# A change to a kernel

A Trainium2 kernel in raw Bass. Each change is traced through the code before it is run; then its result is given, and at the end why.

## The inputs

The reference program's inputs, by name, type and shape:

~~~text
x: float32 [16, 128, 1024]
ctx_4096: float32 [16, 128, 1024]
g_xattn: float32 [2]
g_ffn: float32 [2]
L0_xattn_Wq: float32 [1024, 1024]
L0_xattn_bq: float32 [1024]
L0_xattn_Wk: float32 [1024, 1024]
L0_xattn_bk: float32 [1024]
L0_xattn_Wv: float32 [1024, 1024]
L0_xattn_bv: float32 [1024]
L0_xattn_interference: float32 [16, 4, 4]
L0_xattn_amp: float32 [1]
L0_xattn_Wo: float32 [1024, 1024]
L0_xattn_bo: float32 [1024]
L0_ffn_W: float32 [1024, 1024]
L0_ffn_bias: float32 [1024]
L0_ffn_A: float32 [16, 16, 1024]
L0_ffn_Bf: float32 [16, 1024, 16]
L0_ffn_coeffs: float32 [16]
L0_ffn_scales: float32 [16]
L1_xattn_Wq: float32 [128, 128]
L1_xattn_bq: float32 [128]
L1_xattn_Wk: float32 [128, 128]
L1_xattn_bk: float32 [128]
L1_xattn_Wv: float32 [128, 128]
L1_xattn_bv: float32 [128]
L1_xattn_Wo: float32 [128, 128]
L1_xattn_bo: float32 [128]
L1_ffn_weight: float32 [1024, 1024]
L1_ffn_bias: float32 [1024]
L1_ffn_centroids: float32 [64, 1024]
L1_ffn_assignments: int32 [1024]
~~~

## The kernel

This version passes the check below. Parts that the changes do not touch are left out, as marked.

~~~python
from contextlib import ExitStack
import numpy as np
import concourse.bass as bass
from concourse import mybir
F32 = mybir.dt.float32
F32R = mybir.dt.float32r
BF16 = mybir.dt.bfloat16
I32 = mybir.dt.int32
ALU = mybir.AluOpType
ACT = mybir.ActivationFunctionType
X = mybir.AxisListType.X
P = 128
B = 16
D = 1024
NC = D // P
# ... lines 16 to 21 left out
WIN, PADL = 16, 8
KEYS = 64
QT = KEYS - WIN + 1
NT1 = -(-D // QT)
DPAD = 1048
NCL = 64
QS = 0.25
RAW = 4
START = 32
# ... lines 31 to 37 left out
class Stage(ExitStack):
    def __init__(self, nc):
        super().__init__()
        self.nc, self.sems = nc, []
        self.callback(self.clear)
    def clear(self):
        self.nc.clear_and_free_semaphores(self.sems)
        self.nc.all_engine_barrier()
def scope(nc, ctx):
    def sb(name, shape, dt=F32):
        return ctx.enter_context(nc.sbuf_tensor(name, shape, dt))
    def ps(name, shape, dt=F32):
        return ctx.enter_context(nc.psum_tensor(name, shape, dt))
    def sem(name):
# ... lines 52 to 57 stand in the diff
class FoldedWeight:
    def __init__(self, nc, ctx, e, name, src, raw, banks, scale=1.0):
        sb, ps, sem = scope(nc, ctx)
        self.e, self.rows, self.scale = e, src.rearrange("(o p) c -> o p c", p=P), scale
        self.hi = sb(f"{name}_hi", [P, NC, D], F32R)
        self.lo = sb(f"{name}_lo", [P, NC, D], F32R)
        self.raw, self.banks = raw, banks
        self.loaded = [sem(f"{name}_loaded{k}") for k in range(raw.shape[1])]
        self.folded = sem(f"{name}_folded")
        self.hi_done = sem(f"{name}_hi_done")
        self.lo_done = sem(f"{name}_lo_done")
    def load(self, sp, r):
# ... lines 70 to 72 left out
        sp.dma_start(self.raw[:, r % slots, :], self.rows[r]).then_inc(self.loaded[r % slots], 16)
    def fold(self, pe, r):
        slots, depth = self.raw.shape[1], len(self.banks)
        pe.wait_ge(self.loaded[r % slots], 16 * (r // slots + 1))
        if r >= depth:
            pe.wait_ge(self.lo_done, r - depth + 1)
# ... lines 79 to 87 left out
    def split_hi(self, act, r):
        act.wait_ge(self.folded, r + 1)
        for h in range(2):
            v, hi, _ = self._views(r, h)
            a = act.activation(hi, v, ACT.Copy, scale=self.scale)
        a.then_inc(self.hi_done, 1)
    def split_lo(self, dve, r):
        dve.wait_ge(self.hi_done, r + 1)
        for h in range(2):
            v, hi, lo = self._views(r, h)
            a = dve.scalar_tensor_tensor(lo, v, self.scale, hi.bitcast(F32), ALU.mult, ALU.subtract)
        a.then_inc(self.lo_done, 1)
    def ready(self, pe):
        pe.wait_ge(self.lo_done, NC)
class LowRankWeight:
    def __init__(self, nc, ctx, e, name, src, raw, banks):
        sb, ps, sem = scope(nc, ctx)
        self.e, self.rows, self.raw, self.banks = e, src.rearrange("(o p) c -> o p c", p=P), raw, banks
        self.hi = sb(f"{name}_hi", [P, NC, D], F32R)
        self.lo = sb(f"{name}_lo", [P, NC, D], F32R)
        self.loaded = [sem(f"{name}_loaded{r}") for r in range(NC)]
# ... lines 109 to 115 stand in the diff
        if r > 1:
            pe.wait_ge(self.summed, r - 1)
        for h in range(2):
            for n in range(2):
                m = pe.matmul(self.banks[:, 2 * (r % 2) + h, :], self.e.lr_a[:, n, r * P:(r + 1) * P],
                              self.e.lr_b[:, n, h * 512:(h + 1) * 512], start=n == 0, stop=n == 1)
        m.then_inc(self.lr, 1)
    def add(self, dve, r):
        row = self.raw[:, r, :].rearrange("p (a b) -> p a b", a=2)
        dve.wait_ge(self.loaded[r], 16)
        dve.wait_ge(self.lr, r + 1)
        dve.tensor_tensor(row, self.banks[:, 2 * (r % 2):2 * (r % 2) + 2, :], row, ALU.add).then_inc(self.summed, 1)
# ... lines 128 to 139 stand in the diff
    for j, c in enumerate(chunks):
        for i, (x, y) in enumerate(terms):
            m = pe.matmul(out, a(x, c), b(y, c), start=(i + j == 0), stop=(len(terms) * j + i == n - 1))
    return m
class Norm:
    def __init__(self, nc, ctx, name):
        sb, ps, sem = scope(nc, ctx)
# ... lines 147 to 150 left out
        self.power = sb(f"{name}_power", [P, 1])
        self.mark = sb(f"{name}_mark", [P, 1])
        self.step = sem(f"{name}_step")
        self.root = sem(f"{name}_root")
    def start(self, pool):
        pool.memset(self.power[:], -0.5).then_inc(self.root, 1)
        pool.wait_ge(self.root, 1)
    def pool(self, pool, turns, of=2):
# ... lines 159 to 166 left out
    def run(self, dve, t, k, src, dst):
# ... lines 168 to 171 left out
        dve.memset(self.mark[:], 0.0)
# ... lines 173 to 176 left out
        return dve.tensor_scalar(dst, src, self.mv[:, k, 0:1], self.rstd[:, k:k + 1], ALU.subtract, ALU.mult)
def project_q(nc, e):
    G = B // 2
    with Stage(nc) as ctx:
        sb, ps, sem = scope(nc, ctx)
# ... lines 182 to 199 stand in the diff
        bias_mm = sem("su_bias_mm"); biased = sem("su_biased"); gated = sem("su_gated")
        unit_set = sem("su_unit_set"); unit_out = sem("su_unit_out")
        block = ctx.enter_context(nc.Block())
        by_batch = lambda a: a.rearrange("p (b t) -> p b t", b=2)
        rep = lambda a: a.partition_broadcast(P)
        @block.sync
        def _(sp):
            begin(sp, *q_out)
# ... lines 208 to 214 left out
            def store(g, s, i):
                sp.wait_ge(qlo, done(NC * g + NC - 1))
                for b in range(2):
                    for part in range(2):
                        sp.dma_start(e.q0[2 * g + b][:, part, :],
                                     out[1 - part][:, s, b].rearrange("p o t -> p (o t)").bitcast(F32)
                                     ).then_inc(q_out[s], 16)
# ... lines 222 to 224 left out
            load(1, 1, 0)
            sp.wait_ge(unit_set, 1)
# ... lines 227 to 234 stand in the diff
            ln.pool(pool, G)
        @block.vector
        def _(dve):
# ... lines 238 to 248 left out
            dve.wait_ge(bias_in, 48)
# ... lines 250 to 270 left out
            def outputs(g, s, first):
                for o in range(first, first + NC // 2):
                    dve.wait_ge(qhi, done(NC * g + o))
                    dve.scalar_tensor_tensor(out[1][:, s, :, o, :], by_batch(qb[:, o % 4, 0:2 * P]),
                                             e.bqf[:, o:o + 1], out[0][:, s, :, o, :].bitcast(F32),
                                             ALU.add, ALU.subtract).then_inc(qlo, 1)
# ... lines 277 to 285 left out
        def _(act):
# ... lines 287 to 289 left out
            for dst, src in ((bqk[:, 0, :], e.i["bq0"]), (bqk[:, 1, :], e.i["bk0"]), (bv[:], e.i["bv0"])):
                act.dma_start(dst, src).then_inc(bias_in, 16)
# ... lines 292 to 306 left out
            def outputs(g, s, i, first):
                if first == 0:
                    act.wait_ge(q_out[s], 64 * i + START)
# ... lines 310 to 316 left out
        def _(pe):
# ... lines 318 to 342 left out
            def product(g, s, first):
                pe.wait_ge(xlo, done(2 * g + 1))
                for o in range(first, first + NC // 2):
                    pe.wait_ge(qlo, free(NC * g + o, 4))
                    three_passes(pe, qb[:, o % 4, 0:2 * P],
                                 lambda x, c: (w.hi, w.lo)[x][:, c, o * P:(o + 1) * P],
                                 lambda y, c: xt[y][:, s, c, :], range(NC)).then_inc(mm, 1)
            staggered(pe, G, 2, [(0, lambda g, s, i: product(g, s, 0)), (1, turn),
                                 (0, lambda g, s, i: product(g, s, NC // 2))], between=weights)
def project_kv(nc, e):
    G = B // 2
    with Stage(nc) as ctx:
        sb, ps, sem = scope(nc, ctx)
        raw = sb("kv_raw", [P, RAW, D])
        vout = raw[:, 0:2, :]
        cin = sb("kv_cin", [P, NC, 2 * P])
        ct = [sb("kv_ct_hi", [P, 2, NC, 2 * P], F32R), sb("kv_ct_lo", [P, 2, NC, 2 * P], F32R)]
        banks = ps("kv_banks", [P, 8, 512])
        kb, vb = banks[:, 0:4, :], banks[:, 4:8, :]
        wk = FoldedWeight(nc, ctx, e, "wk", e.i["Wk0"], raw, [banks[:, 2 * k:2 * k + 2, :] for k in range(4)])
        wv = FoldedWeight(nc, ctx, e, "wv", e.i["Wv0"], raw[:, 0:2, :], [vb[:, 0:2, :], vb[:, 2:4, :]])
        k_lo = sb("kv_k_lo", [P, 2, NC, P], F32R)
# ... lines 365 to 371 stand in the diff
            with eng.Fori(0, (G - 2) // 2) as i:
# ... lines 373 to 375 left out
            outputs(G - 1, 1)
        by_batch = lambda a: a.rearrange("p (b t) -> p b t", b=2)
        @block.sync
        def _(sp):
            begin(sp, k_out, *v_out)
# ... lines 381 to 383 left out
            def store_k(g, s, i):
                sp.wait_ge(klo, done(NC * g + NC - 1))
                for b in range(2):
                    for j, r in K_ROWS:
                        src = (k_lo, k_hi)[j % 2][4 * r.start:4 * r.stop, b].rearrange("p o t -> p (o t)")
                        sp.dma_start(e.k0[2 * g + b][r, j, :], src.bitcast(F32)).then_inc(k_out, 16)
            def store_v(g, s, i):
                for k in range(2):
                    sp.wait_ge(vdone, 2 * (2 * g + k) + 2 + START)
                    sp.dma_start(e.v0[2 * g + k], vout[:, k, :]).then_inc(v_out[k], 16)
# ... lines 394 to 400 left out
                wv.load(sp, r)
# ... lines 402 to 409 stand in the diff
            def inputs(g, s):
                dve.wait_ge(chi, done(g))
                dve.tensor_tensor(ct[1][:, s], cin[:], ct[0][:, s].bitcast(F32), ALU.subtract).then_inc(clo, 1)
            def keys_out(g, s, o):
                dve.wait_ge(khi, done(NC * g + o))
                dve.scalar_tensor_tensor(k_lo[:, :, o, :], by_batch(kb[:, o % 4, 0:2 * P]), e.bkf[:, o:o + 1],
                                         k_hi[:, :, o, :].bitcast(F32), ALU.add, ALU.subtract).then_inc(klo, 1)
            def values_out(g, s):
                for k in range(2):
                    dve.wait_ge(v_out[k], 16 * g + START)
# ... lines 420 to 439 left out
        def _(act):
            begin(act, chi, khi)
            def inputs(g, s):
                act.wait_ge(c_in, 16 * g + 16)
                act.wait_ge(vmm, 4 * g - 4 + START)
# ... lines 445 to 449 left out
            def outputs(g, s):
                act.wait_ge(k_out, 160 * g + START)
# ... lines 452 to 464 left out
        def _(pe):
# ... lines 466 to 482 left out
            def product(g, s):
                pe.wait_ge(clo, done(g))
                for o in range(NC):
                    keys(g, s, o)
                values(g, s)
# ... lines 488 to 497 left out
def staggered(eng, units, per_loop, stages, between=None, at=0, started=(), opening=None):
# ... lines 499 to 516 left out
    with eng.Fori(0, turns - 1) as i:
# ... lines 518 to 521 left out
def ffn0_project1(nc, e):
    with Stage(nc) as ctx:
# ... lines 524 to 546 stand in the diff
        @block.sync
        def _(sp):
            begin(sp, *x_out, *v_out, *qk_out[0], *qk_out[1])
# ... lines 550 to 555 left out
            def store_x2(t, s, i):
                sp.wait_ge(summed, done(2 * t + 1))
                sp.dma_start(e.x2[t], x2[:, s % 2, :]).then_inc(x_out[s % 2], 16)
            def store_qk(j, dram):
                def store(t, s, i):
                    sp.wait_ge(qk_done[j], done(t))
                    sp.dma_start(dram[t], qk[j][:, s % 2, :]).then_inc(qk_out[j][s % 2], 16)
                return store
# ... lines 564 to 569 stand in the diff
            sp.dma_start(biasb[:], e.i["bf0"].partition_broadcast(P)).then_inc(bias_in, 16)
            for r in range(2, RAW):
# ... lines 572 to 574 left out
                w.load(sp, r)
            for dst, src in ((wt[:], e.i["WT1"]), (b[:], e.i["b1"]), (bvb[:], e.i["bv1"].partition_broadcast(P))):
# ... lines 577 to 591 stand in the diff
            ln2.start(pool)
            root = lambda t, s, i: ln1.pool_tile(pool, t, s % 2)
            root(0, 0, 0)
# ... lines 595 to 601 stand in the diff
        @block.vector
        def _(dve):
            begin(dve, ready, xlo, summed, normed, vdone)
            def normalise(t, s, i):
# ... lines 606 to 610 left out
                dve.wait_ge(bias_in, 16)
                dve.scalar_tensor_tensor(xin[:, s, :], biasb[:], gate, xin[:, s, :],
                                         ALU.mult, ALU.add).then_inc(based, 1)
            def turned_lo(t, s, i):
                dve.wait_ge(xhi, done(t))
                dve.tensor_tensor(xt[1][:, s % 2].rearrange("p (a c) t -> p a (c t)", a=2), tb,
                                  xt[0][:, s % 2].rearrange("p (a c) t -> p a (c t)", a=2).bitcast(F32),
                                  ALU.subtract).then_inc(xlo, 1)
            def output(h):
                def run(t, s, i):
# ... lines 621 to 623 left out
                    dve.wait_ge(x_out[k], 16 * (2 * i + s // 2) + START)
# ... lines 625 to 631 left out
            def values(t, s, i):
                dve.wait_ge(vmm, done(t))
                dve.wait_ge(v_out[s % 2], 16 * (2 * i + s // 2) + START)
# ... lines 635 to 642 left out
            turned_lo(0, 0, 0)
            w.add(dve, 2)
# ... lines 645 to 650 stand in the diff
            dve.wait_ge(scaled, 1)
            staggered(dve, B, 4, [(3, normalise), (2, turned_lo), (1, output(0)), (1, output(1)),
# ... lines 653 to 655 left out
        def _(act):
            begin(act, xhi, *qk_done)
            def qk_bias(j):
                def run(t, s, i):
                    act.wait_ge(pmm[j], done(t))
                    act.wait_ge(qk_out[j][s % 2], 16 * (2 * i + s // 2) + START)
                    act.activation(halves(qk[j][:, s % 2, :]), pb, ACT.Identity, bias=b[:, j:j + 1]).then_inc(qk_done[j], 1)
# ... lines 663 to 675 left out
            staggered(act, B, 4, [(0, qk_bias(1)), (2, turned_hi), (0, qk_bias(0))], started=(turned_hi,))
        @block.tensor
        def _(pe):
            begin(pe, turned, mm, pmm[0], pmm[1], vmm)
            def turn(t, s, i):
# ... lines 681 to 683 left out
                    m = pe.transpose(tb[:, c // 4, c % 4 * P:(c % 4 + 1) * P],
                                     rows[:, s % 2, c * P:(c + 1) * P], e.ident[:])
# ... lines 686 to 698 stand in the diff
                            m = pe.matmul(gb[:, h, :], xt[x][:, s % 2, c, :], (w.hi, w.lo)[y][:, c, h * 512:h * 512 + 512],
                                          start=c == x == y == 0, stop=c == NC - 1 and x == 1)
                    m.then_inc(mm, 1)
                return run
# ... lines 703 to 725 left out
def attend1_select(nc, e, raw, raw_in):
    LOOP = 4
    N = B * NT1 // 4
    PER = LOOP * NT1 // 4
    ROWS = 2 * QT
    live, outs = slice(0, KEYS + QT), slice(0, ROWS)
    LIVE = KEYS + QT
    A_COLS = slice(3 * ROWS + LIVE, 4 * ROWS + LIVE)
    first = lambda g: g * NT1 // 4
    last = lambda g: (g * NT1 + NT1 - 1) // 4
# ... lines 736 to 747 stand in the diff
        pt = sb("a_pt", [P, 3, 8, ROWS])
        osb = sb("a_osb", [P, 3, 4, ROWS])
# ... lines 750 to 754 left out
        wt = sb("se_wt", [P, P]); b = sb("se_b", [P, 4]); gbo = sb("se_gbo", [P, 1])
        cent = sb("se_cent", [P, NC, NCL]); iota = sb("se_iota", [NCL, 1]); onehot = sb("se_onehot", [NCL, D])
# ... lines 757 to 766 stand in the diff
        const = sem("a_const"); zeroed = sem("a_zeroed"); pads = [sem(f"a_pads{k}") for k in range(4)]; ps_zeroed = sem("a_ps_zeroed"); go = sem("a_go")
        qk_in = [sem(f"a_qk_in{k}") for k in range(2)]
# ... lines 769 to 776 left out
        x_out = sem("se_x_out"); logit = sem("se_logit"); lows = sem("se_lows"); lowed = sem("se_lowed")
# ... lines 778 to 790 left out
            return run
# ... lines 792 to 797 stand in the diff
                    if first(g) != s:
# ... lines 799 to 806 left out
            def load_values(u, s, i):
                for g in range(LOOP):
# ... lines 809 to 811 left out
                    sp.wait_ge(v_ready, 2 * (t - 1) + START)
                    sp.wait_ge(pads[2], 1)
                    rows = e.v1[t]
                    for odd in range(2):
# ... lines 816 to 820 left out
                        sp.dma_start(vraw[odd * KEYS + PADL:odd * KEYS + KEYS, slot, 0, :],
                                     rows[0:KEYS - PADL, chans]).then_inc(v_in[slot], 16)
                        t0 = QT * (NT1 - 1) - PADL
                        sp.dma_start(vraw[odd * KEYS:odd * KEYS + D - t0, slot, NT1 - 1, :],
# ... lines 825 to 831 left out
            def store_xt(t, g, k, nth):
# ... lines 833 to 838 stand in the diff
                    for dst, src in ((wt[:], e.i["WT1"][:, 3, :]), (b[:], e.i["b1"]), (iota[:], e.i["iota"]),
                                     (assign, e.i["assign"].partition_broadcast(NCL)),
# ... lines 841 to 843 left out
                if r >= 0:
                    sp.dma_start(raw[:, r, :], e.i["WfT1"][r * P:(r + 1) * P, :]).then_inc(raw_in[r], 16)
            staggered(sp, N, PER, [(3, each(store_x3)), (0, each(store_xt)), (17, load), (15, load_values),
                                   (9, each(load_x2))], opening=others)
            for r in range(NC):
                sp.wait_ge(raw_in[r], 16)
            for k in range(2):
                sp.wait_ge(x3_out[k], 16 * (B // 2) + START)
                sp.wait_ge(xt_out[k], 16 * (B // 2) + START)
        @block.gpsimd
        def _(pool):
# ... lines 855 to 863 left out
            def values(u, s, i):
                for g in range(LOOP):
                    if first(g) == s or middle(g) == s:
# ... lines 867 to 870 left out
                        pool.wait_ge(v_ready, 2 * (LOOP * i + g) + late + START)
# ... lines 872 to 875 left out
            def shift(u, s, i):
                k = s % 3
                pool.wait_ge(maxed, done(u))
                pool.tensor_tensor(sm[live, k], sm[live, k],
                                   nmax[live, k, :].unsqueeze(2).to_broadcast([LIVE, 16, KEYS]), ALU.add).then_inc(shifted, 1)
# ... lines 881 to 884 left out
            def deviation(t, g, k, nth):
# ... lines 886 to 888 left out
                pool.tensor_tensor(negm[:, col], mv[:, k, 0:1], minus[:], ALU.mult).then_inc(scaled, 1)
                pool.tensor_tensor(rstd[:, col], veps[:, col], power[:], ALU.pow).then_inc(scaled, 1)
# ... lines 891 to 894 left out
        def _(dve):
# ... lines 896 to 945 left out
            def lowest(t, g, k, nth):
                dve.wait_ge(logit, done(t))
                dve.tensor_reduce(low[:, k, 0:1], x_bank[:, 0, 0:NCL], X, ALU.max, negate=True).then_inc(lows, 1)
                dve.wait_ge(lows, t + 1)
                dve.tensor_scalar(low[:, k, 1:2], low[:, k, 0:1], 10.0, None, ALU.mult).then_inc(lowed, 1)
            def choose(t, g, k, nth):
# ... lines 952 to 956 left out
                dve.tensor_scalar(hits[:], ex[:, k, :], share[:, 0:1], 0.01, ALU.mult, ALU.is_gt).then_inc(small, 1)
                dve.wait_ge(small, 4 * t + 3)
                dve.tensor_tensor(seen[:], seen[:], hits[:], ALU.max)
                dve.tensor_reduce(any_[:], hits[:], X, ALU.max).then_inc(small, 1)
# ... lines 961 to 966 left out
            dve.tensor_scalar(sel[:], x_bank[0:NCL, 0, 0:1].to_broadcast([NCL, P]), 1.0, None, ALU.min).then_inc(fin, 1)
# ... lines 968 to 971 left out
        def _(act):
# ... lines 973 to 993 left out
            def projected(t, g, k, nth):
                act.wait_ge(prep, 2)
                act.wait_ge(o_mm, done(t))
                act.wait_ge(x3_out[k], 16 * nth + START)
# ... lines 998 to 1004 left out
            def rows_out(t, g, k, nth):
                act.wait_ge(x_turned, done(t))
                act.wait_ge(xt_out[k], 16 * nth + START)
                act.wait_ge(logit, free(t))
                act.activation(xt[:, k].rearrange("p (a c) t -> p a (c t)", a=2), x_bank[:], ACT.Copy).then_inc(x_out, 1)
# ... lines 1010 to 1016 left out
        def _(pe):
# ... lines 1018 to 1035 left out
            def turn_attention(u, s, i):
                pe.wait_ge(divided, done(u))
                pe.wait_ge(a_out, free(u, 1))
                pe.wait_ge(ev_t, done(min(u + 3, N - 1) if isinstance(u, int) else u + 3))
# ... lines 1040 to 1090 left out
            def logits(t, g, k, nth):
                pe.wait_ge(x_out, done(t))
# ... lines 1093 to 1097 left out
            pe.wait_ge(chosen, done(B - 1))
            pe.matmul(x_bank[0:NCL, 0, 0:1], seen[:], ones[:], start=True, stop=True).then_inc(fin_pe, 1)
# ... lines 1100 to 1103 left out
def attention0(nc, e):
    G, L = 4, 7
    N = B * NU
    pairs = 16
    with Stage(nc) as ctx:
        sb, ps, sem = scope(nc, ctx)
# ... lines 1110 to 1122 left out
        gbias = sb("wo_gbias", [P, D])
        wraw = sb("wo_raw", [P, RAW, D])
        mark = sb("a0_mark", [P, 1])
        s_bank = ps("a0_s_bank", [P, 2, 512]); st_bank = ps("a0_st_bank", [P, 2, 512])
        o_bank = ps("a0_o_bank", [P, 1, 512]); b_bank = ps("a0_b_bank", [P, 1, 512])
        gb = ps("wo_gb", [P, 2, 512])
        zeroed = sem("a0_zeroed"); bias_in = sem("wo_bias_in"); scaled = sem("wo_scaled")
# ... lines 1130 to 1133 left out
        shift_in = [sem(f"a0_shift_in{k}") for k in range(2)]
        st_done = sem("a0_st_done"); expd = sem("a0_expd"); valued = sem("a0_valued"); ev_o = sem("a0_ev_o")
# ... lines 1136 to 1142 stand in the diff
        def twice(a):
            return a.rearrange("r p x -> (r p) x").unsqueeze(1).to_broadcast([64, 2, a.shape[2]])
        def group_last(s):
            return s % G == G - 1
# ... lines 1147 to 1153 stand in the diff
                slot, b = s // G, 2 * i + s // NU
                sp.wait_ge(st_done, done(u - 13))
# ... lines 1156 to 1165 left out
            def load_x(u, s, i):
                if s % NU == 0:
                    k = s // NU
                    sp.wait_ge(out_sem[k], 16 * i + START)
                    sp.dma_start(xin[:, k, :], e.i["x"][2 * i + k]).then_inc(x_in[k], 16)
                if isinstance(u, int) and u == N - NU:
# ... lines 1172 to 1175 left out
            def store(u, s, i):
                if s % NU == NU - 1:
                    k = s // NU
# ... lines 1179 to 1192 stand in the diff
            pool.memset(vpad[:], 0.0).then_inc(zeroed, 1)
            pool.wait_ge(zeroed, 1)
# ... lines 1195 to 1198 left out
            def values(i, k):
                b = 2 * i + k
                pool.wait_ge(v_in, 16 * (b + 1))
                pool.wait_ge(valued, NU * (b - 1) + START)
# ... lines 1203 to 1206 left out
            def residual(i, k):
                pool.wait_ge(x_in[k], 16 * (i + 1))
                pool.tensor_tensor(xin[:, k, :], xin[:, k, :], gbias[:], ALU.add).then_inc(based, 1)
            values(0, 0)
            for r in range(NC):
# ... lines 1212 to 1214 left out
                pool.tensor_tensor(w[1][:, r, :], wraw[:, r % RAW, :], w[0][:, r, :].bitcast(F32),
                                   ALU.subtract).then_inc(wlo, 1)
# ... lines 1217 to 1224 left out
        def _(dve):
            begin(dve, maxed, normed, xlo, summed)
            dve.wait_ge(bias_in, 16)
            dve.tensor_scalar(gbias[:], gbias[:], e.gate[:, 0:1], None, ALU.mult).then_inc(scaled, 1)
# ... lines 1229 to 1233 left out
            def rows_lo(u, s, i):
                dve.wait_ge(xhi, done(u))
                dve.tensor_tensor(xt[1][:, s % 2, :], b_bank[:, 0, t_cols], xt[0][:, s % 2, :].bitcast(F32),
                                  ALU.subtract).then_inc(xlo, 1)
# ... lines 1238 to 1263 left out
        def _(act):
            begin(act, expd, ev_o, xhi)
            def shift(u, s, i):
# ... lines 1267 to 1272 left out
                act.activation(nrow[:, k, :], b_bank[0:UH * G, 0, n_cols], ACT.Copy).then_inc(rowed, 1)
                act.wait_ge(rowed, g + 1)
                act.dma_start(qs[0:65:64, s // G, :, :].bitcast(F32), nrow[:, k, :].bitcast(F32)).then_inc(shift_in[k], 16)
# ... lines 1276 to 1290 left out
        def _(pe):
            begin(pe, scored, st_done, valued, back, mm)
            pe.wait_ge(zeroed, 2)
            def turn_max(u, s, i):
                if group_last(s):
                    pe.wait_ge(maxed, done(u))
                    pe.wait_ge(normed, done(u - L - 1))
                    pe.transpose(b_bank[0:UH * G, 0, n_cols], nmax[:, s // G % 2, :], e.ident[:]).then_inc(turned, 1)
# ... lines 1299 to 1331 left out
            def turn(u, s, i):
# ... lines 1333 to 1335 left out
                if group_last(turned_with) and not ended:
                    pe.wait_ge(rowed, 4 * i + turned_with // G + 1)
# ... lines 1338 to 1346 left out
            def product(u, s, i):
                c, k = s % NU, s % 2
                pe.wait_ge(wlo, c + 1)
                pe.wait_ge(xlo, done(u))
                for y, x in ((0, 0), (1, 0), (0, 1)):
                    for h in range(2):
                        if c == 0 and x == y == 0:
                            pe.wait_ge(summed, done(2 * (2 * i + s // NU) - 2 + h))
                        m = pe.matmul(gb[:, h, :], xt[x][:, k, :], w[y][:, c, h * 512:(h + 1) * 512],
                                      start=c == 0 and x == y == 0, stop=c == NU - 1 and x == 1)
                m.then_inc(mm, 1)
            staggered(pe, N, 16, [(L + 3, score), (4, score_t), (L + 2, turn_max), (3, value), (1, turn),
                                  (0, product), (2, turn_back)])
def ffn1(nc, e, raw):
    with Stage(nc) as ctx:
        sb, ps, sem = scope(nc, ctx)
# ... lines 1363 to 1369 left out
        bias_in = sem("f1_bias_in"); masked = sem("f1_masked")
# ... lines 1371 to 1373 left out
        out_sem = [sem(f"f1_out{k}") for k in range(2)]
# ... lines 1375 to 1378 left out
        def _(sp):
            begin(sp, *out_sem)
# ... lines 1381 to 1386 left out
            def load_bias(s):
                if s == -2:
                    sp.dma_start(biasb[:], e.i["bf1"].partition_broadcast(P)).then_inc(bias_in, 16)
            def store(t, s, i):
                for h in range(2):
                    part = slice(h * 512, h * 512 + 512)
                    sp.wait_ge(summed, done(2 * t + h))
                    sp.dma_start(e.out[t][:, part], out[:, s % 2, part]).then_inc(out_sem[s % 2], 16)
            staggered(sp, B, 4, [(3, load_rows), (2, load_x), (0, store)], opening=load_bias)
            for k in range(2):
                sp.wait_ge(out_sem[k], 32 * (B // 2) + START)
        @block.vector
        def _(dve):
            begin(dve, xlo, summed)
            def weights(r):
                dve.wait_ge(whi, r + 1)
                dve.tensor_tensor(w[1][:, r, :], raw[:, r, :], w[0][:, r, :].bitcast(F32), ALU.subtract).then_inc(wlo, 1)
            def rows_lo(t, s, i):
                dve.wait_ge(xhi, t + 1)
                dve.wait_ge(mm, 2 * t - 2 + START)
                dve.tensor_tensor(flat(xt[1][:, s % 2]), rows[:, s % 2, :], flat(xt[0][:, s % 2]).bitcast(F32),
                                  ALU.subtract).then_inc(xlo, 1)
# ... lines 1409 to 1412 left out
            def output(t, s, i):
                k = s % 2
                dve.wait_ge(based, t + 1)
                dve.wait_ge(out_sem[k], 32 * (2 * i + s // 2) + START)
# ... lines 1417 to 1430 left out
            dve.wait_ge(bias_in, 16)
# ... lines 1432 to 1436 left out
        def _(act):
            def weights(r):
                act.activation(w[0][:, r, :], raw[:, r, :], ACT.Copy).then_inc(whi, 1)
            def rows_hi(t, s, i):
                act.wait_ge(r_in[s % 2], 16 * (2 * i + s // 2 + 1))
                act.wait_ge(mm, 2 * t - 2 + START)
# ... lines 1443 to 1450 left out
        def _(pe):
            begin(pe, mm)
            def product(t, s, i):
                k = s % 2
                pe.wait_ge(xlo, done(t))
                pe.wait_ge(summed, free(2 * t + 1, 4))
                for c in range(NC):
                    pe.wait_ge(wlo, c + 1)
                    for x, y in ((0, 0), (0, 1), (1, 0)):
                        for h in range(2):
                            m = pe.matmul(gb[:, 2 * k + h, :], xt[x][:, k, c, :], w[y][:, c, h * 512:(h + 1) * 512],
                                          start=c == 0 and x == y == 0, stop=c == NC - 1 and x == 1)
                            if c == NC - 1 and x == 1:
                                m.then_inc(mm, 1)
            staggered(pe, B, 4, [(0, product)])
# ... lines 1466 to 1471 stand in the diff
        attend1_select(nc, e, raw, raw_in)
# ... lines 1473 to 1479 stand in the diff
    e.x1 = dram("x1", [B, P, D]); e.x2 = dram("x2", [B, P, D]); e.x3 = dram("x3", [B, P, D])
    e.q1 = dram("q1", [B, P, D]); e.k1 = dram("k1", [B, P, D])
    e.v1 = dram("v1", [B, D, P]); e.xT = dram("xT", [B, P, NC, P])
    with ExitStack() as ctx:
        sb, ps, sem = scope(nc, ctx)
        e.ident = sb("ident_sb", [P, P])
        e.gate = sb("gate", [P, 4])
        e.token_gate = sb("token_gate", [P, B])
        e.out = out
        with ExitStack() as early:
            sb, ps, sem = scope(nc, early)
# ... lines 1491 to 1494 left out
        with ExitStack() as factors:
            sb, ps, sem = scope(nc, factors)
# ... lines 1497 to 1500 left out
def layout(x, ctx_4096, g_xattn, g_ffn, L0_xattn_Wq, L0_xattn_bq, L0_xattn_Wk, L0_xattn_bk, L0_xattn_Wv, L0_xattn_bv,
# ... lines 1502 to 1515 left out
    band = np.where((keys >= queries) & (keys < queries + WIN), 0.0, -1e30).astype(np.float32)
# ... lines 1517 to 1545 left out
def kernel(**inputs):
# ... lines 1547 to 1550 left out
    ins = {name[3:]: nc.dram_tensor(name, a.shape, mybir.dt.from_np(a.dtype), kind="ExternalInput").ap()
# ... lines 1552 to 1556 left out
~~~

## The check

Each version is built for the chip and then run in the instruction-level simulator with its race detector on. The run must end, and the outputs must be finite and agree with the reference within bounds. A version can fail by a data race, a semaphore race, a deadlock, NaN or inf, wrong values, a read of memory that it has not written, or a refusal by the build. The simulator fills memory that was never written with NaN and refuses most reads of bytes that still belong to an earlier tile. The race detector takes semaphore waits and drains, with what follows from them, as order. Queue order serves between TensorE's matmuls and transposes, except in the row-tile case below; on another engine it does not order a compute instruction's write after an earlier compute instruction's read, whatever the distance. It also counts as data races, when nothing orders them, two engines on one PSUM bank and 32-partition quadrant, reads included; two matmuls from different row tiles of one tiling mode into one bank and quadrant; and two Pool instructions in which different Q7 cores both read or both write the same 16 partitions, the cores being counted from each operand's start partition. A wait on an engine's compute instruction covers its earlier compute instructions. Most reads of SBUF or PSUM bytes last written under another tensor's name are refused, padding included.

## Change 1, to the kernel above

~~~diff
--- before.py
+++ after.py
@@ -52,6 +52,9 @@
         ctx.sems.append(nc.alloc_semaphore(name=name))
         return ctx.sems[-1]
     return sb, ps, sem
+def later(e, nc, name):
+    e.later.append(nc.alloc_semaphore(name=name))
+    return e.later[-1]
 def begin(eng, *sems):
     for s in sems:
         eng.sem_inc(s, START)
@@ -109,7 +112,7 @@
         self.lr = sem(f"{name}_lr")
         self.summed = sem(f"{name}_summed")
         self.hi_done = sem(f"{name}_hi_done")
-        self.lo_done = sem(f"{name}_lo_done")
+        self.lo_done = [sem(f"{name}_lo_done"), sem(f"{name}_lo_last")]
     def load(self, sp, r):
         sp.dma_start(self.raw[:, r, :], self.rows[r]).then_inc(self.loaded[r], 16)
     def product(self, pe, r):
@@ -128,12 +131,12 @@
     def split_hi(self, act, r):
         act.wait_ge(self.summed, r + 1)
         act.activation(self.hi[:, r, :], self.raw[:, r, :], ACT.Copy).then_inc(self.hi_done, 1)
-    def split_lo(self, pool, r):
-        pool.wait_ge(self.hi_done, r + 1)
-        pool.tensor_tensor(self.lo[:, r, :], self.raw[:, r, :], self.hi[:, r, :].bitcast(F32),
-                           ALU.subtract).then_inc(self.lo_done, 1)
+    def split_lo(self, eng, r):
+        eng.wait_ge(self.hi_done, r + 1)
+        eng.tensor_tensor(self.lo[:, r, :], self.raw[:, r, :], self.hi[:, r, :].bitcast(F32),
+                          ALU.subtract).then_inc(self.lo_done[r // 6], 1)
     def ready(self, pe, r):
-        pe.wait_ge(self.lo_done, r + 1)
+        pe.wait_ge(self.lo_done[r // 6], r % 6 + 1)
 def three_passes(pe, out, a, b, chunks):
     terms = [(0, 0), (0, 1), (1, 0)]
     n = len(chunks) * len(terms)
@@ -182,18 +185,18 @@
         ln = Norm(nc, ctx, "qln")
         xin = sb("q_xin", [P, 4, D]); xn = sb("q_xn", [P, 2, D])
         xt = [sb("q_xt_hi", [P, 2, NC, 2 * P], F32R), sb("q_xt_lo", [P, 2, NC, 2 * P], F32R)]
-        out = [sb("q_out_hi", [P, 2, 2, NC, P], F32R), sb("q_out_lo", [P, 2, 2, NC, P], F32R)]
         tb = ps("q_tb", [P, 4, 512]); qb = ps("q_qb", [P, 4, 512])
         w = FoldedWeight(nc, ctx, e, "wq", e.i["Wq0"], sb("wq_raw", [P, RAW, D]),
                          [qb[:, 0:2, :], qb[:, 2:4, :], tb[:, 0:2, :], tb[:, 2:4, :]], QS)
         x_in = [sem(f"q_x_in{k}") for k in range(4)]
         normed = sem("q_normed"); turned = sem("q_turned"); xhi = sem("q_xhi"); xlo = sem("q_xlo")
         mm = sem("q_mm"); qhi = sem("q_qhi"); qlo = sem("q_qlo")
-        q_out = [sem(f"q_q_out{s}") for s in range(2)]
+        q_out = e.q_out = [later(e, nc, f"q_q_out{s}") for s in range(2)]
         rep_mask = sb("rep_mask", [P, P]); perm = sb("perm", [P, P])
         coef = sb("coef", [P, NC, M]); amp = sb("amp", [P, 1]); coefs = sb("coefs", [P, NC, M])
         tmp = sb("tmp", [P, NC, P]); bqk = sb("bqk", [P, 2, NC]); bv = sb("bv", [P, NC])
         bvr = sb("bvr", [P, NC, P]); graw = sb("graw", [P, 4]); unit = sb("unit", [P, D])
+        out = [sb("q_out_hi", [P, 2, 2, NC, P], F32R), sb("q_out_lo", [P, 2, 2, NC, P], F32R)]
         pb, pv = qb[:, 0, :], qb[:, 2:4, :]
         fold_in = sem("su_fold_in"); bias_in = sem("su_bias_in"); ident_in = sem("su_ident_in"); gate_in = sem("su_gate_in")
         coefs_set = sem("su_coefs"); masked = sem("su_masked"); folded = sem("su_folded"); bvr_set = sem("su_bvr")
@@ -227,8 +230,6 @@
             sp.dma_start(e.k0[:, 0:32:16, 0, :], unit[:]).then_inc(unit_out, 16)
             staggered(sp, G, 2, [(2, load), (0, store)], started=(load,))
             sp.wait_ge(unit_out, 16)
-            for k in range(2):
-                sp.wait_ge(q_out[k], 64 * (G // 2) + START)
         @block.gpsimd
         def _(pool):
             pool.memset(unit[:], 1.0).then_inc(unit_set, 1)
@@ -365,7 +366,7 @@
         k_hi = raw[:, 2:4, :].rearrange("p b (o t) -> p b o t", o=NC).bitcast(F32R)
         c_in = sem("kv_c_in"); chi = sem("kv_chi"); clo = sem("kv_clo"); mm = sem("kv_mm")
         khi = sem("kv_khi"); klo = sem("kv_klo"); vmm = sem("kv_vmm"); vdone = sem("kv_vdone")
-        k_out = sem("kv_k_out"); v_out = [sem(f"kv_v_out{s}") for s in range(2)]
+        k_out = e.k_out = later(e, nc, "kv_k_out"); v_out = e.v_out = [later(e, nc, f"kv_v_out{s}") for s in range(2)]
         block = ctx.enter_context(nc.Block())
         ctx_t = e.i["ctxT"].rearrange("(c p) t -> p c t", p=P)
         def others(eng, inputs, outputs):
@@ -402,8 +403,6 @@
             load(1, 1, 0)
             staggered(sp, G, 2, [(2, load), (0, store_k), (0, store_v)], started=(load,))
             sp.wait_ge(k_out, 160 * G + START)
-            for k in range(2):
-                sp.wait_ge(v_out[k], 16 * G + START)
         @block.vector
         def _(dve):
             begin(dve, clo, klo, vdone)
@@ -524,23 +523,24 @@
         sb, ps, sem = scope(nc, ctx)
         ln1 = Norm(nc, ctx, "fln"); ln2 = Norm(nc, ctx, "pln")
         shared = sb("f0_shared", [P, 8, D])
+        banks = ps("f0_banks", [P, 8, 512])
+        w = LowRankWeight(nc, ctx, e, "f0", e.i["WfT0"], shared, banks[:, 4:8, :])
         qk = [shared[:, 2 * j:2 * j + 2, :] for j in range(2)]
         xin = sb("f0_xin", [P, 4, D]); rows = sb("f0_rows", [P, 2, D])
         xt = [sb("f0_xt_hi", [P, 2, NC, P], F32R), sb("f0_xt_lo", [P, 2, NC, P], F32R)]
         biasb = sb("f0_biasb", [P, D]); x2 = sb("f0_x2", [P, 2, D])
         wt = sb("p1_wt", [P, 4, P]); b = sb("p1_b", [P, 4]); bvb = sb("p1_bvb", [P, P])
         xn = sb("p1_xn", [P, 2, D]); cin = sb("p1_cin", [P, 2, D]); vout = sb("p1_v", [P, 2, NC, P])
-        banks = ps("f0_banks", [P, 8, 512])
         tb, gb, pb, vb = banks[:, 0:2, :], banks[:, 2:4, :], banks[:, 4:6, :], banks[:, 6:8, :]
-        w = LowRankWeight(nc, ctx, e, "f0", e.i["WfT0"], shared, banks[:, 4:8, :])
         w_in = sem("p1_w_in"); scaled = sem("p1_scaled"); bias_in = sem("f0_bias_in")
         x_in = [sem(f"f0_x_in{k}") for k in range(4)]; c_in = [sem(f"p1_c_in{k}") for k in range(2)]
         ready = sem("f0_ready"); turned = sem("f0_turned"); xhi = sem("f0_xhi"); xlo = sem("f0_xlo")
         mm = sem("f0_mm"); based = sem("f0_based"); summed = sem("f0_res_added")
         normed = sem("p1_normed"); pmm = [sem("p1_qmm"), sem("p1_kmm")]; qk_done = [sem("p1_q_done"), sem("p1_k_done")]
         vmm = sem("p1_vmm"); vdone = sem("p1_vdone")
-        x_out = [sem(f"f0_x_out{k}") for k in range(2)]; v_out = [sem(f"p1_v_out{k}") for k in range(2)]
-        qk_out = [[sem(f"p1_{c}_out{k}") for k in range(2)] for c in "qk"]
+        x_out = [later(e, nc, f"f0_x_out{k}") for k in range(2)]; v_out = [later(e, nc, f"p1_v_out{k}") for k in range(2)]
+        qk_out = [[later(e, nc, f"p1_{c}_out{k}") for k in range(2)] for c in "qk"]
+        e.f0_out = [*x_out, *v_out, *qk_out[0], *qk_out[1]]
         block = ctx.enter_context(nc.Block())
         halves = lambda a: a.rearrange("p (a b) -> p a b", a=2)
         gate = e.gate[:, 2:3]
@@ -564,6 +564,8 @@
             def store_v(t, s, i):
                 sp.wait_ge(vdone, done(t))
                 sp.dma_start(e.v1[t].rearrange("(c p) o -> p c o", p=P), vout[:, s % 2]).then_inc(v_out[s % 2], 16)
+            for k in range(2):
+                sp.wait_ge(e.x1_out[k], 16 * (B // 2 - 1) + START)
             load_x(0, 0, 0)
             for r in range(2):
                 w.load(sp, r)
@@ -577,15 +579,12 @@
                 sp.dma_start(dst, src).then_inc(w_in, 16)
             load_x(2, 2, 0)
             load_x(3, 3, 0)
+            for k in range(2):
+                sp.wait_ge(e.x1_out[k], 16 * (B // 2) + START)
             load_ctx(0, 0, 0)
             steps = [(4, load_x), (1, load_ctx), (0, store_qk(1, e.k1)), (1, store_x2),
                      (0, store_qk(0, e.q1)), (0, store_v)]
             staggered(sp, B, 4, steps, started=(load_x, load_ctx))
-            for k in range(2):
-                sp.wait_ge(x_out[k], 16 * (B // 2) + START)
-                sp.wait_ge(v_out[k], 16 * (B // 2) + START)
-                sp.wait_ge(qk_out[0][k], 16 * (B // 2) + START)
-                sp.wait_ge(qk_out[1][k], 16 * (B // 2) + START)
         @block.gpsimd
         def _(pool):
             ln1.start(pool)
@@ -595,7 +594,7 @@
             for r in range(3):
                 w.split_lo(pool, r)
             root(1, 1, 0)
-            for r in range(3, NC):
+            for r in range(3, 6):
                 w.split_lo(pool, r)
             root(2, 2, 0)
             staggered(pool, B, 4, [(3, root), (1, lambda t, s, i: ln2.pool_tile(pool, t, s % 2))], started=(root,))
@@ -645,6 +644,8 @@
             normalise(1, 1, 0)
             for r in range(3, NC):
                 w.add(dve, r)
+            for r in range(6, NC):
+                w.split_lo(dve, r)
             dve.wait_ge(w_in, 48)
             dve.tensor_scalar(wt[:, 0, :], wt[:, 0, :], QS, None, ALU.mult)
             dve.tensor_scalar(b[:, 0:1], b[:, 0:1], QS, None, ALU.mult).then_inc(scaled, 1)
@@ -686,13 +687,16 @@
                 m.then_inc(turned, 1)
             def product(h):
                 def run(t, s, i):
+                    if isinstance(t, int) and t + h == 0:
+                        w.product(pe, 2)
+                        w.product(pe, 3)
                     if h == 0:
                         pe.wait_ge(xlo, done(t))
                     pe.wait_ge(summed, free(2 * t + h))
                     opening = isinstance(t, int) and t + h == 0
                     for c in range(NC):
-                        if opening and c + 2 < NC:
-                            w.product(pe, c + 2)
+                        if opening and 0 < c < NC - 3:
+                            w.product(pe, c + 3)
                         if opening:
                             w.ready(pe, c)
                         for x, y in ((0, 0), (0, 1), (1, 0)):
@@ -736,12 +740,13 @@
     middle = lambda g: (g * NT1 + NT1 // 2) // 4
     with Stage(nc) as ctx:
         sb, ps, sem = scope(nc, ctx)
+        mark = sb("a_mark", [P, 1]); power = sb("se_power", [P, 1]); minus = sb("se_minus", [P, 1])
+        band = sb("a_band", [P, KEYS]); order = sb("a_order", [P, KEYS + QT])
+        seen = sb("se_seen", [P, NCL]); ones = sb("se_ones", [P, 1])
         qs = sb("a_qs", [P, 2, DPAD])
         ks = sb("a_ks", [P, 2, 4, DPAD])
         vraw = sb("a_vraw", [P, 2, NT1, 4 * HD])
         vpad = sb("a_vpad", [P, 2, NT1, 4, HD + 1])
-        band = sb("a_band", [P, KEYS]); order = sb("a_order", [P, KEYS + QT])
-        mark = sb("a_mark", [P, 1])
         sm = sb("a_sm", [P, 3, 16, KEYS])
         nmax = sb("a_nmax", [P, 3, 16])
         probs = sb("a_probs", [P, 3, 8, P])
@@ -757,10 +762,10 @@
         assign = x3[0:NCL, 1, :].bitcast(I32)
         stats = sb("se_stats", [P, 2, 6]); mv = sb("se_mv", [P, 2, 2]); veps = sb("se_veps", [P, 2])
         negm = sb("se_negm", [P, 2]); rstd = sb("se_rstd", [P, 2]); nmr = sb("se_nmr", [P, 2])
-        power = sb("se_power", [P, 1]); minus = sb("se_minus", [P, 1]); dmark = sb("se_dmark", [P, 1])
+        dmark = sb("se_dmark", [P, 1])
         low = sb("se_low", [P, 2, 2]); ex = sb("se_ex", [P, 2, NCL]); total = sb("se_total", [P, 1]); share = sb("se_share", [P, 1])
-        hits = sb("se_hits", [P, NCL]); seen = sb("se_seen", [P, NCL]); any_ = sb("se_any", [P, 1])
-        ones = sb("se_ones", [P, 1]); sel = sb("se_sel", [NCL, P])
+        hits = sb("se_hits", [P, NCL]); any_ = sb("se_any", [P, 1])
+        sel = sb("se_sel", [NCL, P])
         s_bank = ps("a_s_bank", [P, 2, 512]); t_bank = ps("a_t_bank", [P, 2, 512])
         o_bank = ps("a_o_bank", [P, 1, 512]); b_bank = ps("a_b_bank", [P, 1, 512])
         x_bank = ps("se_x_bank", [P, 2, 512])
@@ -792,6 +797,8 @@
         @block.sync
         def _(sp):
             begin(sp, *x3_out, *xt_out)
+            for k in range(8):
+                sp.wait_ge(e.f0_out[k], 16 * (B // 2 - 1) + START)
             sp.wait_ge(pads[0], 2)
             def load(u, s, i):
                 for g in range(LOOP):
@@ -833,6 +840,9 @@
                 sp.wait_ge(x_out, done(t))
                 sp.dma_start(e.xT[t], xt[:, k]).then_inc(xt_out[k], 16)
             def others(s):
+                if s == -15:
+                    for k in range(8):
+                        sp.wait_ge(e.f0_out[k], 16 * (B // 2) + START)
                 if s == -16:
                     sp.dma_start(band[:], e.i["band"]).then_inc(const, 16)
                 if s == -14:
@@ -1136,7 +1146,7 @@
         back = sem("a0_back"); inv = sem("a0_inv"); normed = sem("a0_normed")
         tposed = sem("wo_tposed"); xhi = sem("wo_xhi"); xlo = sem("wo_xlo"); mm = sem("wo_mm")
         x_in = [sem(f"wo_x_in{k}") for k in range(2)]; based = sem("wo_based"); summed = sem("wo_summed")
-        out_sem = [sem(f"wo_out{k}") for k in range(2)]
+        out_sem = e.x1_out = [later(e, nc, f"wo_out{k}") for k in range(2)]
         lr_in = sem("f0_lr_in"); lr_scaled = sem("f0_lr_scaled"); ce = sb("f0_ce", [P, 3, 2])
         block = ctx.enter_context(nc.Block())
         b_cols = slice(0, 2 * P); n_cols = slice(2 * P, 3 * P); t_cols = slice(3 * P, 4 * P)
@@ -1147,7 +1157,9 @@
         @block.sync
         def _(sp):
             begin(sp, *out_sem)
-            sp.dma_start(gbias[:], e.i["bo0"].partition_broadcast(P)).then_inc(bias_in, 16)
+            for k in range(2):
+                sp.wait_ge(e.q_out[k], 64 * (B // 4) + START)
+                sp.wait_ge(e.v_out[k], 16 * (B // 2 - 1) + START)
             def load_half(u, s, i):
                 if s % G:
                     return
@@ -1179,14 +1191,17 @@
                     sp.wait_ge(summed, done(2 * (2 * i + k) + 1))
                     sp.dma_start(e.x1[2 * i + k], xin[:, k, :]).then_inc(out_sem[k], 16)
             def load_weights(s):
+                if s == -15:
+                    sp.dma_start(gbias[:], e.i["bo0"].partition_broadcast(P)).then_inc(bias_in, 16)
+                if s == -12:
+                    for k in range(2):
+                        sp.wait_ge(e.v_out[k], 16 * (B // 2) + START)
                 r = s + NC
                 if r >= 0:
                     if r >= RAW:
                         sp.wait_ge(wlo, r - RAW + 1)
                     sp.dma_start(wraw[:, r % RAW, :], e.i["WoT0"][r * P:(r + 1) * P, :]).then_inc(w_in[r % RAW], 16)
             staggered(sp, N, 16, [(0, store), (16, load_half), (14, load_values), (6, load_x)], opening=load_weights)
-            for k in range(2):
-                sp.wait_ge(out_sem[k], 16 * (B // 2) + START)
         @block.gpsimd
         def _(pool):
             pool.memset(mark[:], 0.0)
@@ -1466,6 +1481,7 @@
 def attend1_select_ffn1(nc, e):
     with Stage(nc) as ctx:
         sb, ps, sem = scope(nc, ctx)
+        ctx.sems.extend(e.later)
         raw = sb("f1_raw", [P, NC, D])
         raw_in = [sem(f"f1_raw_in{r}") for r in range(NC)]
         e.row_mask = sb("row_mask", [P, D])
@@ -1473,7 +1489,7 @@
         ffn1(nc, e, raw)
 def program(nc, ins, out):
     e = Env()
-    e.i = ins
+    e.i, e.later = ins, []
     dram = lambda name, shape, dt=F32: nc.dram_tensor(name, shape, dt).ap()
     e.q0 = dram("q0", [B, 32, 2, 32 * P]); e.k0 = dram("k0", [B, 32, 4, 32 * P])
     e.v0 = dram("v0", [B, P, D])
~~~

### Trace

1. The hunks in order.
- `later` allocates semaphores into `e.later`, outside any stage's `sems`.
- `lo_done` becomes two semaphores, indexed by `r // 6`.
- project_q: `out` moves to the end of the SBUF list. `q_out` becomes late, and its closing wait goes.
- project_kv: `k_out` and `v_out` become late. The closing `v_out` waits go, the `k_out` wait stays.
- ffn0: `banks` and `w` are allocated earlier. Three output groups become late and their closing waits go. `x1_out` waits are added. Pool splits rows 3 to 5, DVE rows 6 and 7. The PE opening order changes.
- attend1: small tensors move to the front. `f0_out` waits are added at the start and at s == -15.
- attention0: `out_sem` becomes late. `q_out` and `v_out` waits are added, the gbias load moves to s == -15, and the closing wait goes.
- The final stage clears `e.later`.

2. Semaphore values. `B` is 16, `G` is 8. The q wait was `64 * (G // 2) + START` = 288, and is now `64 * (B // 4) + START` = 288. The v wait was 16*8+32 = 160, and is now 144 then 160. x1 has 8 stores per slot: 144 then 160. Each group in `f0_out` has 8 per slot: 144 then 160. The eight entries are 2 + 2 + 2 + 2. The counts agree.

3. Can 144 be met by a mixture of the seventh and eighth stores? The Trainium skill's DMA page warns of this where two DMAs share a semaphore in flight. For v, `values_out` has `dve.wait_ge(v_out[k], 16 * g + START)`, and `store_v` waits for `vdone`. The eighth store therefore follows completion of seven. f0's `qk_bias`, `output` and `values` hold the same form of wait. attention0's `load_x` waits for `16 * i + START` before xin is refilled, and the residual and store depend on that. No mixture arises.

4. Clears. A stage clears only its `sems`. The late ones join `ctx.sems` of the last stage, whose SP has by then reached the full counts for v, q, x1 and f0, and project_kv keeps `sp.wait_ge(k_out, 160 * G + START)`. The barrier and clear come at that stage's end. `begin` adds START once to each. This closes.

5. DRAM reads. attention0 reads q0 after 288. Its first v0 loads at lead 14 come after 144, which covers `v0[0]` to `v0[13]`, and s == -12 waits for the rest. ffn0 loads x1[0] to x1[3] after 144, which covers x1[0] to x1[13], and later rows follow 160. These close.

6. The `lo_done` split. Pool increments entry 0 for r = 0..5, reaching 6. DVE increments entry 1 for 6 and 7, reaching 2. `ready` for r = 5 waits for 6, for r = 6 waits for 1 on entry 1. One engine increments each, so no mixed counts. Both operands of DVE's `tensor_tensor` are SBUF starting at partition 0, which is legal.

7. PE opening. Previously c = 0..5 issued products 2..7. Now 2 and 3 are issued first, then c = 1..4 gives 4..7, complete and in order. Product 2 waits for `summed` 1, and product 7 waits for 6. DVE performs `add(2)` after `turned_lo(0)`, which waits for `xhi`, so for ACT's `turned_hi(0)` behind `split_hi` of rows 0 and 1, and for no product after 1. `add(3..7)` need products 3 to 7, and 7 is issued at c = 4, after `ready` for row 4, which Pool produces from `add(4)`, hence product 4, issued at c = 1. DVE's splits of 6 and 7 follow `add(7)`, and `ready(6)` is later. Do the products disturb the accumulation in `gb`? LowRank uses banks 4 to 7 and `gb` uses 2 and 3, so no zero region is shared. No cycle is visible.

8. SBUF reuse after project_q. The last `store` reads both `out` tensors, one set per slot. Each is `[P, 2, 2, NC, P]`: 4096 words, 16384 bytes, 32768 for both. ACT's `act.wait_ge(q_out[s], 64 * i + START)` covers earlier uses only. With i = 0..3 the largest awaited count is 224, so the final stores of slots 0 and 1 are not covered. The removed wait for 288 was what covered them.

9. Does project_kv have anything for them? `e.q_out` is a new name, so no omitted unchanged line can read it, and the changed lines read it first in attention0. The setup in project_q makes the biases that kv uses as `e.bkf`, so kv follows q.

10. Do kv's bytes meet `out`? kv_raw is 16 KiB, cin 8, ct 32, wk 64, wv 64, k_lo 8: 192 KiB. The Trainium skill's SBUF page gives about 208 KiB usable. That leaves 16 KiB at most, smaller than the 32 KiB of `out`, so overlap is forced wherever the allocator puts them. From the printed order, project_q has xin 16, xn 8, xt 32, wq 64, raw 16, which is 136 KiB, then about 13 KiB of small tensors plus coefs, then `out`, roughly at 150 to 182. In kv, wv_hi is about 120 to 152 and wv_lo 152 to 184. `wv.split_hi` on ACT and `split_lo` on DVE or another engine write there.

11. What orders those writes after the q stores' reads? ACT's chain is `loaded` to `folded` to `split_hi`. `loaded` belongs to another SP DMA. The skill's DMA page says completion is not FIFO per issuing engine, and that the ordering an author has is the completion semaphore. It also says a strongly ordered increment follows earlier writes of the same SDMA engine. With k = 16 on both transfers, that makes corruption unlikely on silicon, yet it is not a wait on `q_out`. The stage barrier joins engines; nothing printed makes it wait for a DMA. The write is therefore unordered by the detector's stated rules, unless it credits a later DMA on the same queue.

12. The same pattern in later stages. `f0_shared` holds q and k output slots near the bottom of ffn0, and attend1 places qs after about 1 KiB of small tensors. SP has `sp.wait_ge(pads[0], 2)` and loads qs and ks at lead 17, before the full `f0_out` wait at s == -15. The eighth q and k stores may still be reading those bytes. The Norm sizes are left out, so the exact offset is open, but qs at 8384 bytes and ks at 33536 span well past any small front tensors. The pad writers are left out, and no unchanged line can wait on `e.f0_out`. attention0 likewise issues `pool.memset(vpad[:], 0.0)` without a v wait; its address is not printed.

13. Space. Moved tensors keep their size, so no stage grows.

14. Weighing. Counts, clears, DRAM reads and the PE opening hold. The strongest finding is the overwriting of project_q's `out` in project_kv while its last stores have no awaited completion, and the qs reuse in attend1 is a second. The doubt is whether later DMAs on SP's queue count as order. Forecast: a data race, first met in project_kv.

Verdict before the run: it fails with a data race (chance of passing: 36 in 100).

### Result

The version passed the check. It also gave the right result on a Trainium2 chip.

## Why change 1 passed

A near version failed with a data race:

~~~text
RaceCondition: Single-core race (core 0)
WRITE(a_mark) without proper synchronization with prior op READ(f0_x2) that updates f0_x_out1 to 160, but this WRITE only waited on f0_x_out1 >= 144. The prior op is SDMA packets on HWDGE queue of SP (qSPDynamicHW) engines 0,1,2,3,4,5,6,7,8,9,10,11,12,13,14,15 (#408 on engine 0).
Prior Instruction I-6949 :  SP DMACopy wait:S[f0_res_added]>=64 out=[dt.float32@x2_set+1966080:[[1024, 128], [1, 1024]]] in=[dt.float32@f0_x2_set+1024:[[2048, 128], [1, 1024]]] queue=qSPDynamicHW mode=Copy oob_is_err=True cce_op=AluOpType.bypass single_packet=False ant_dge_precooked=True  update:S[f0_x_out1]+=16
[cut]
~~~

From that version to this one:

~~~diff
--- before.py
+++ after.py
@@ -524,4 +524,6 @@
         ln1 = Norm(nc, ctx, "fln"); ln2 = Norm(nc, ctx, "pln")
         shared = sb("f0_shared", [P, 8, D])
+        banks = ps("f0_banks", [P, 8, 512])
+        w = LowRankWeight(nc, ctx, e, "f0", e.i["WfT0"], shared, banks[:, 4:8, :])
         qk = [shared[:, 2 * j:2 * j + 2, :] for j in range(2)]
         xin = sb("f0_xin", [P, 4, D]); rows = sb("f0_rows", [P, 2, D])
@@ -530,7 +532,5 @@
         wt = sb("p1_wt", [P, 4, P]); b = sb("p1_b", [P, 4]); bvb = sb("p1_bvb", [P, P])
         xn = sb("p1_xn", [P, 2, D]); cin = sb("p1_cin", [P, 2, D]); vout = sb("p1_v", [P, 2, NC, P])
-        banks = ps("f0_banks", [P, 8, 512])
         tb, gb, pb, vb = banks[:, 0:2, :], banks[:, 2:4, :], banks[:, 4:6, :], banks[:, 6:8, :]
-        w = LowRankWeight(nc, ctx, e, "f0", e.i["WfT0"], shared, banks[:, 4:8, :])
         w_in = sem("p1_w_in"); scaled = sem("p1_scaled"); bias_in = sem("f0_bias_in")
         x_in = [sem(f"f0_x_in{k}") for k in range(4)]; c_in = [sem(f"p1_c_in{k}") for k in range(2)]
@@ -741,10 +741,11 @@
     with Stage(nc) as ctx:
         sb, ps, sem = scope(nc, ctx)
+        mark = sb("a_mark", [P, 1]); power = sb("se_power", [P, 1]); minus = sb("se_minus", [P, 1])
+        band = sb("a_band", [P, KEYS]); order = sb("a_order", [P, KEYS + QT])
+        seen = sb("se_seen", [P, NCL]); ones = sb("se_ones", [P, 1])
         qs = sb("a_qs", [P, 2, DPAD])
         ks = sb("a_ks", [P, 2, 4, DPAD])
         vraw = sb("a_vraw", [P, 2, NT1, 4 * HD])
         vpad = sb("a_vpad", [P, 2, NT1, 4, HD + 1])
-        band = sb("a_band", [P, KEYS]); order = sb("a_order", [P, KEYS + QT])
-        mark = sb("a_mark", [P, 1])
         sm = sb("a_sm", [P, 3, 16, KEYS])
         nmax = sb("a_nmax", [P, 3, 16])
@@ -762,8 +763,8 @@
         stats = sb("se_stats", [P, 2, 6]); mv = sb("se_mv", [P, 2, 2]); veps = sb("se_veps", [P, 2])
         negm = sb("se_negm", [P, 2]); rstd = sb("se_rstd", [P, 2]); nmr = sb("se_nmr", [P, 2])
-        power = sb("se_power", [P, 1]); minus = sb("se_minus", [P, 1]); dmark = sb("se_dmark", [P, 1])
+        dmark = sb("se_dmark", [P, 1])
         low = sb("se_low", [P, 2, 2]); ex = sb("se_ex", [P, 2, NCL]); total = sb("se_total", [P, 1]); share = sb("se_share", [P, 1])
-        hits = sb("se_hits", [P, NCL]); seen = sb("se_seen", [P, NCL]); any_ = sb("se_any", [P, 1])
-        ones = sb("se_ones", [P, 1]); sel = sb("se_sel", [NCL, P])
+        hits = sb("se_hits", [P, NCL]); any_ = sb("se_any", [P, 1])
+        sel = sb("se_sel", [NCL, P])
         s_bank = ps("a_s_bank", [P, 2, 512]); t_bank = ps("a_t_bank", [P, 2, 512])
         o_bank = ps("a_o_bank", [P, 1, 512]); b_bank = ps("a_b_bank", [P, 1, 512])
~~~

The easiest place to break is a compute write at the start of a stage, while the last stores of the previous stage still read the same bytes. The near run shows it: `a_mark` was written after only `f0_x_out1 >= 144`, while nothing ordered it after the read of the store of `f0_x2` that raises it to 160.

Two moves separate them.
- `w` now precedes `xin`, so its 64 KiB pushes `x2` from 76 KiB past the norm tensors to 140.
- `mark`, `power`, `minus`, `band`, `order`, `seen` and `ones`, 980 bytes in all, now come before `qs`. The outer stage puts `raw` (32 KiB) and `row_mask` (4 KiB) below them, so they likely fall on the tail of `shared` or on `w.hi`, which no DMA stores.

The `q` and `k` slots, the first 16 KiB of `shared`, likely lie under `raw` and `row_mask`. `raw` loads only when `r >= 0`, likely after the 160 wait at `s == -15`.

For project_q's `out`, the deciding rule is the DMA page's: when a later descriptor on one SDMA engine's queue completes, an earlier one has finished reading. The wv splits follow `pe.wait_ge(self.loaded[r % slots], 16 * (r // slots + 1))`, a later SP load on all 16 engines. The q0 stores, from 128 partitions to 32 DRAM rows, also use 16. The simulator and the chip both gave a good result.

The trace in hindsight. Step 11 went wrong. It took "completion is not FIFO" to mean that a later load's semaphore proves nothing about an earlier store. The same page separates reads from writes: on one SDMA engine's queue, completion of the later descriptor guarantees the earlier read. The store's use of `out` is a read, and `wv.load` is later on SP's queue, with k = 16 on both. Step 10's overlap is plausible, but it is therefore ordered through `loaded`, `folded` and `hi_done`.

Step 7 has a slip that does not change its conclusion: at c = 4 the code issues product 7 before `w.ready(pe, c)`, so product 7 follows `ready` for row 3, not row 4.

Step 12 is also false about `qs`. It put `qs` near the bottom of attend1 and forgot `raw = sb("f1_raw", [P, NC, D])` and `row_mask`, 36 KiB allocated first by the enclosing stage. So `qs` likely starts past the `q` and `k` slots.

No step placed `x2` against the attend1 tensors, although step 1 listed both moves; that was the place at risk. Step 12's other suspicion, the `vpad` memset in attention0, stays open on the printed lines, but the run reported nothing there.

To carry over. When a stage's closing store waits are dropped, lay the next stages' early compute writes, enclosing stage's tensors included, over the stored buffers. An awaited later DMA on the same queue and the same engines covers an earlier store's read, while a compute write over the source of an SP store, as here, that follows neither such a wait nor one on the store's own semaphore is exposed.
